# A change to a kernel

A Trainium2 kernel in raw Bass. Each change is traced through the code before it is run; then its result is given, and at the end why.

## The inputs

The reference program's inputs, by name, type and shape:

~~~text
x: float32 [2, 1024, 256]
ctx_1024: float32 [2, 77, 256]
mask_BxS2_if1: int32 [2, 77]
L0_attn_qW: float32 [4, 64, 64]
L0_attn_qb: float32 [4, 64]
L0_attn_kW: float32 [4, 64, 64]
L0_attn_kb: float32 [4, 64]
L0_attn_vW: float32 [4, 64, 64]
L0_attn_vb: float32 [4, 64]
L0_attn_oW: float32 [4, 64, 64]
L0_attn_ob: float32 [4, 64]
L0_attn_J: float32 [256]
L0_xattn_W0: float32 [256, 256]
L0_xattn_W1: float32 [256, 256]
L0_ffn_w1: float32 [8, 256, 1024]
L0_ffn_b1: float32 [8, 1024]
L0_ffn_w2: float32 [8, 1024, 256]
L0_ffn_b2: float32 [8, 256]
L1_attn_A_param: float32 [256]
L1_attn_B_vec: float32 [256]
L1_attn_C_vec: float32 [256]
L1_attn_D_vec: float32 [256]
L1_attn_W_proj: float32 [256, 256]
L1_attn_b_proj: float32 [256]
L1_attn_gamma: float32 [256]
L1_attn_beta: float32 [256]
L1_xattn_Wq: float32 [256, 256]
L1_xattn_bq: float32 [256]
L1_xattn_Wk: float32 [256, 256]
L1_xattn_bk: float32 [256]
L1_xattn_Wv: float32 [256, 256]
L1_xattn_bv: float32 [256]
L1_xattn_Wo: float32 [256, 256]
L1_xattn_bo: float32 [256]
L1_ffn_w_gate: float32 [768, 256]
L1_ffn_w_up: float32 [768, 256]
L1_ffn_w_down: float32 [256, 768]
~~~

## The kernel

This version passes the check below. Parts that the changes do not touch are left out, as marked.

~~~python
from contextlib import ExitStack
import concourse.bass as bass
import numpy as np
from concourse import mybir
F32 = mybir.dt.float32
F16 = mybir.dt.float16
I16 = mybir.dt.int16
U16 = mybir.dt.uint16
I32 = mybir.dt.int32
ACT = mybir.ActivationFunctionType
ALU = mybir.AluOpType
AX = mybir.AxisListType
# ... lines 13 to 24 left out
E, FF = 8, 1024
FT = FF // P
TE = T // E
# ... lines 28 to 39 left out
MEM_X, FFN_X, CONV_X, XA_X, QFF_X = range(0, 5 * G4, G4)
CONV_N = (CONV_X, CONV_X + 1, CONV_X + 2, CONV_X + 4)
XA_N = (CONV_X + 3, XA_X + 1, XA_X + 2, XA_X + 3)
LN_A, LN_B, LN_C, LN_E, LN_F = 0, 8, 8 + G4, 8 + 3 * G4 + E, 9 + 4 * G4 + E
LN_CN = tuple(range(LN_C, LN_C + E - 2)) + (LN_C + E + 2, LN_C + E + 3)
LN_DN = tuple(range(LN_CN[5] + 1, LN_CN[6])) + tuple(range(LN_CN[7] + 1, LN_E))
# ... lines 46 to 66 left out
def decoder(nc, a, out):
    w_kept = nc.dram_tensor("w_kept", (P, 18, D), F32, kind="Internal").ap()
    with ExitStack() as ctx:
        sems = {}
        def sem(name):
            if name not in sems:
                sems[name] = ctx.enter_context(nc.semaphore(name))
            return sems[name]
        WORDS = 53200
        arena = ctx.enter_context(nc.sbuf_tensor("arena", [P, WORDS], F32))
        PS = ctx.enter_context(nc.psum_tensor("banks", [P, 8, 512], F32))
# ... lines 78 to 114 left out
        vecT = keep(E * FT + 6 * KD)
        b1T = vecT[:, 0:E * FT].rearrange("p (e k) -> p e k", e=E)
        convA, convB, convC, convD, bqT, bkT = (vecT[:, E * FT + KD * i:E * FT + KD * i + KD] for i in range(6))
# ... lines 118 to 183 left out
        b2b = mid(E, D)
# ... lines 185 to 239 left out
        def bank(n, dt=F32):
# ... lines 241 to 245 left out
        def _(sp):
# ... lines 247 to 259 left out
            sp.dma_start(vraw[0:E * FT], a["L0_ffn_b1"].rearrange("e (k p) -> (e k) p", p=P)).then_inc(sem("vec_in"), 16)
            for i, w in enumerate(("attn_A_param", "attn_B_vec", "attn_C_vec", "attn_D_vec", "xattn_bq", "xattn_bk")):
                sp.dma_start(vraw[E * FT + KD * i:E * FT + KD * i + KD], a["L1_" + w].rearrange("(k p) -> k p", p=P)).then_inc(sem("vec_in"), 16)
# ... lines 263 to 303 left out
            sp.dma_start(b2b.rearrange("p e d -> p (e d)"), row(a["L0_ffn_b2"].rearrange("e d -> (e d)")).to_broadcast([P, E * D])).then_inc(sem("ffn_b_in"), 16)
# ... lines 305 to 310 left out
            for e in range(4, 8):
                sp.wait_ge(sem("ffn_y_mm"), e - 2)
# ... lines 313 to 323 left out
        def _(pool):
# ... lines 325 to 338 left out
            def ln_power(step, n, at=0):
                pool.wait_ge(sem("ln_stat"), step + 1)
                pool.tensor_scalar(veps[:, at:at + n], mv[:, at:at + n, 1], LN_EPS, None, ALU.add).then_inc(sem("ln_eps"), 1)
                pool.wait_ge(sem("ln_eps"), step + 1)
                pool.tensor_tensor(rstd[:, at:at + n], veps[:, at:at + n], expo[:, at:at + n], ALU.pow).then_inc(sem("ln_rstd"), 1)
# ... lines 344 to 363 left out
                if 3 <= t < TB - 1:
                    low_part(t - 3)
            low_part(TB - 3)
            low_part(TB - 2)
            def late_norm(t):
                pool.wait_ge(sem("qk_biased"), t + 1)
                pool.wait_ge(sem("nrm"), min(t - 1, TB))
                pool.wait_ge(sem("qn"), t - 1)
                qk = qk_sb[t].rearrange("p m c d -> p (m c d)")
                pool.tensor_tensor(sq[t % 2], qk, qk, ALU.mult).then_inc(sem("sq"), 1)
                pool.wait_ge(sem("sq"), t + 1)
                s4 = sq[t % 2].rearrange("p (m c d) -> p m c d", m=2, c=NQ)
                pool.tensor_tensor(s4[:, :, 0:2], s4[:, :, 0:2], s4[:, :, 2:4], ALU.add).then_inc(sem("n2_half"), 1)
                pool.wait_ge(sem("n2_half"), t + 1)
                pool.tensor_tensor(n2[t % 2], s4[:, :, 0], s4[:, :, 1], ALU.add).then_inc(sem("n2"), 1)
            def late_low(t):
                pool.wait_ge(sem("qn"), t + 1)
                u0 = NP * (t // TB)
                src = qn[t % 2].rearrange("p m c d -> p m (c d)").rearrange("p m (u w) -> p m u w", u=NP)
                for m in range(2):
                    hi, lo = (QKH[:, m, u0:u0 + NP, t % TB, part, :] for part in range(2))
                    ins = pool.tensor_tensor(lo, src[:, m], hi, ALU.subtract)
                ins.then_inc(sem("qk_lo"), 1)
            def x_plus_bias(g):
                pool.wait_ge(sem("x_tr"), 4 * g + 4)
                pool.tensor_tensor(X[:, 4 * g:4 * g + 4, :], X[:, 4 * g:4 * g + 4, :],
                                   bq4[:, 3:4, :].to_broadcast([P, 4, D]), ALU.add).then_inc(sem("x_plus_bo"), 1)
            pool.wait_ge(sem("vs"), 1)
            late_norm(TB)
            for t in range(TB, T):
                if t + 1 < T:
                    late_norm(t + 1)
                late_low(t)
                if t in (TB + 2, TB + 4):
                    x_plus_bias((t - TB) // 2 - 1)
            for q in range(8):
                if q < 2:
                    pool.wait_ge(sem("att"), 2 * q + 2)
                    x_plus_bias(2 + q)
                ln_power(LN_A + q, 2, 2 * (q % 2))
            for hop in range(2):
                for g in range(G4):
                    pool.memset(memT[hop][g], 0.0).then_inc(sem("memT_zeroed"), 1)
            for g in range(G4):
                ln_power(LN_B + g, 4, 4 * (g % 2))
            pool.memset(hmask, 1.0).then_inc(sem("l1_mask"), 1)
            pool.wait_ge(sem("l1_mask"), 1)
            pool.affine_select(out=hmask, in_=hmask, compare_op=ALU.is_ge, fill=0.0, base=0,
                               pattern=[[-DH, HC]], channel_multiplier=1).then_inc(sem("l1_mask"), 1)
            pool.wait_ge(sem("l1_mask"), 2)
            pool.affine_select(out=hmask, in_=hmask, compare_op=ALU.is_ge, fill=0.0, base=DH - 1,
                               pattern=[[DH, HC]], channel_multiplier=-1).then_inc(sem("l1_mask"), 1)
            pool.memset(vmask, 1.0).then_inc(sem("l1_mask"), 1)
            pool.wait_ge(sem("l1_mask"), 4)
            for n, (i0, i1) in enumerate(((0, 3), (3, NC5))):
                pool.affine_select(out=vmask[:, i0:i1], in_=vmask[:, i0:i1], compare_op=ALU.is_ge, fill=0.0, base=CHUNK[i0],
                                   pattern=[[P, i1 - i0], [-LC, HC]], channel_multiplier=1).then_inc(sem("l1_mask"), 1)
                pool.wait_ge(sem("l1_mask"), 5 + 2 * n)
                pool.affine_select(out=vmask[:, i0:i1], in_=vmask[:, i0:i1], compare_op=ALU.is_ge, fill=0.0, base=LC - 1 - CHUNK[i0],
                                   pattern=[[-P, i1 - i0], [LC, HC]], channel_multiplier=-1).then_inc(sem("l1_mask"), 1)
            pool.wait_ge(sem("ffn_b_in"), 16)
            pool.wait_ge(sem("l1_kv"), 6)
            for e in range(E):
                pool.wait_ge(sem("xg_tr"), FFN_X + e // 2 + 1)
# ... lines 428 to 434 stand in the diff
            for e in range(E - 2):
                ln_power(LN_CN[e], 2)
                if e in (1, E // 2):
                    g = e // 2 // 2
                    if g == 0:
                        pool.wait_ge(sem("l1_wT"), 4)
                    x_plus_bproj(g)
                    x_plus_beta(g)
# ... lines 443 to 450 stand in the diff
                                   bc1[:, 3:4, :].to_broadcast([P, 4, D]), ALU.add).then_inc(sem("x_plus_box"), 1)
            def weights(n):
                pool.wait_ge(sem("xa_rs"), n + 1)
                pool.tensor_tensor(Ex[n % 4], Ex[n % 4], rdx[:, n % 4, :, None].to_broadcast([P, HC, LC]), ALU.mult).then_inc(sem("xa_w"), 1)
            x_plus_bo(0)
            weights(0)
            weights(1)
# ... lines 458 to 467 stand in the diff
                    x_plus_bo(n // 8 + 1)
            for half in range(2):
                ln_power(LN_E + 3 + half, 2, 2 * half)
            def largest(n, col):
                pool.wait_ge(sem("amax"), n + 1)
                pool.partition_all_reduce(sc[:, col + 10:col + 11], sc[:, col:col + 1], P, MAXABS).then_inc(sem("gmax"), 1)
            largest(0, 3)
            largest(1, 4)
            largest(2, 2)
            largest(3, 6)
            for i, (t, n) in enumerate(FINAL):
                ln_power(LN_F + i, n)
        @block.scalar
        def _(act):
            act.dma_start(Jb, row(a["L0_attn_J"]).to_broadcast([P, D])).then_inc(sem("j_in"), 16)
            act.wait_ge(sem("j_red"), 1)
            act.activation(Jk, Jb, ACT.Sin, accum_out=jred).then_inc(sem("j_sin"), 1)
            act.wait_ge(sem("j_sin"), 1)
            act.activation(ec, jred, ACT.Exp, scale=0.1 / D).then_inc(sem("j_exp"), 1)
            act.wait_ge(sem("quat_w_in"), 16 * 8)
            for c in (1, 3):
                for o in range(NQ):
                    ins = act.activation(Wq4[64:128, c // 2, :, DQ * o:DQ * o + DQ], wraw[64:128, :, c ^ o, :], ACT.Copy, scale=sgn(c, o))
            ins.then_inc(sem("quat_w_upper"), 1)
            def x_evac(t):
                act.wait_ge(sem("x_tr"), t + 1)
                if t >= 2:
                    act.wait_ge(sem("v_mm"), t - 1)
                act.activation(xTs[t % 2], bank(t % 2)[:, 0:KD * P].rearrange("p (k n) -> p k n", k=KD), ACT.Copy).then_inc(sem("xT"), 1)
            def v_evac(t):
                act.wait_ge(sem("v_mm"), t + 1)
                act.activation(VV[:, NP * (t // TB):NP * (t // TB) + NP, t % TB, :],
                               bank(3 + 2 * (t % 2))[:, 0:D].rearrange("p (u w) -> p u w", u=NP), ACT.Copy).then_inc(sem("v_evac"), 1)
            def square(t):
                act.wait_ge(sem("qk_biased"), t + 1)
                if t >= 2:
                    act.wait_ge(sem("n2"), t - 1)
                act.activation(sq[t % 2], qk_sb[t].rearrange("p m c d -> p (m c d)"), ACT.Square).then_inc(sem("sq"), 1)
            def norm(t):
                act.wait_ge(sem("n2"), t + 1)
                if t >= 2:
                    act.wait_ge(sem("qn"), t - 1)
                act.activation(nrm[t % 2].rearrange("p m d -> p (m d)"), n2[t % 2].rearrange("p m d -> p (m d)"), ACT.Sqrt,
                               scale=1.0 / QK_UP ** 2, bias=qeps).then_inc(sem("nrm"), 1)
            def high(t):
                act.wait_ge(sem("qn"), t + 1)
                u0 = NP * (t // TB)
                act.activation(QKH[:, :, u0:u0 + NP, t % TB, 0, :],
                               qn[t % 2].rearrange("p m c d -> p m (c d)").rearrange("p m (u w) -> p m u w", u=NP), ACT.Copy).then_inc(sem("qk_hi"), 1)
            act.wait_ge(sem("const"), 9)
            x_evac(0)
            for t in range(HT):
                if t + 1 < HT:
                    x_evac(t + 1)
                if t == TB:
                    norm(TB - 1)
                if 3 <= t < TB:
                    high(t - 3)
                if t < TB:
                    square(t)
                v_evac(t)
                if 1 <= t < TB:
                    norm(t - 1)
                if t in (TB - 1, TB):
# ... lines 532 to 551 left out
            def xT_evac(n, g, b0=0):
                act.wait_ge(sem("xg_tr"), n + 1)
                act.activation(XT[:, :, 512 * g:512 * g + 512], PS[:, b0:b0 + 2, :], ACT.Copy).then_inc(sem("xgT"), 1)
# ... lines 555 to 563 left out
            for g in range(G4 + 1):
                if g < G4:
                    xT_evac(MEM_X + g, g)
# ... lines 567 to 572 left out
            l1_weight(1)
            for g in range(1, G4):
                mem_evac(0, g)
                mem_exp(1, g - 1)
            mem_exp(1, G4 - 1)
            for n in (2, 3, 4):
                l1_weight(n)
            for g in range(G4):
                mem_evac(1, g)
            for g in range(G4):
                xT_evac(FFN_X + g, g, 2 * (g % 2))
            act.wait_ge(sem("vec_T"), 1)
            act.activation(sc[:, 20:22], convA, ACT.Sigmoid).then_inc(sem("conv_a"), 1)
            act.sem_inc(sem("ffn_h_free"), FT)
            def expert_gelu(e, slot, y_count):
                for f in range(FT):
                    act.wait_ge(sem("ffn_h_mm"), 8 * e + (f | 1) + 1)
                    if f == 0:
                        act.wait_ge(sem("ffn_y_mm"), y_count)
                    act.activation(hT[slot][:, f, :], PS[:, f // 2, 256 * (f % 2):256 * (f % 2) + 256], ACT.Gelu_apprx_tanh,
                                   bias=b1T[:, e, f:f + 1] if isinstance(e, int) else b1T[:, bass.ds(e, 1), f]).then_inc(sem("ffn_h_free"), 1)
            def conv_gelu(n):
                act.wait_ge(sem("conv"), n + 1)
                act.activation(conv_r[n], conv_r[n], ACT.Gelu).then_inc(sem("conv_gelu"), 1)
            with act.Fori(0, E // 2 - 1) as i:
                for s in range(2):
                    expert_gelu(2 * i + s, s, 2 * i + 1)
            conv_gelu(0)
            conv_gelu(1)
            expert_gelu(E - 2, 0, E - 1)
            expert_gelu(E - 1, 1, E - 1)
            xT_evac(CONV_N[2], 2, 6)
            xT_evac(XA_N[0], 0, 6)
            act.activation(sc[:, 39:40], ones, ACT.Exp)
            def q_evac(g):
                for c in range(KD):
                    act.wait_ge(sem("xa_q_mm"), 2 * g + c + 1)
                    if g >= 2:
                        act.wait_ge(sem("xa_s"), 8 * (g - 1))
                    act.activation(qTx[g % 2][:, c, :], bank(6 + c), ACT.Identity, bias=bqT[:, c:c + 1]).then_inc(sem("xa_q"), 1)
            def numer(n):
                act.wait_ge(sem("xa_mn"), n + 1)
                if n >= 4:
                    act.wait_ge(sem("xa_ptr"), n - 3)
                for h in range(HC):
                    ins = act.activation(Ex[n % 4][:, h, :], PS[:, 2 * (n % 2) + h // 4, LC * (h % 4):LC * (h % 4) + LC], ACT.Exp,
                                         scale=-1.0, bias=mxs[:, 8 * (n % 4) + h:8 * (n % 4) + h + 1])
                ins.then_inc(sem("xa_e"), 1)
            def p_evac(n):
                t, k = n // 2, n % 2
                g, j = t // 4, t % 4
                act.wait_ge(sem("xa_ptr"), n + 1)
                if g >= 2 and n % 8 == 0:
                    act.wait_ge(sem("xa_pv"), 2 * (g - 1))
                act.activation(PTx[g % 2][:, NC5 * k:NC5 * k + 4, P * j:P * j + P], bank(4).rearrange("p (c n) -> p c n", c=4), ACT.Copy)
                act.activation(PTx[g % 2][0:2 * REST, NC5 * k + 4, P * j:P * j + P], bank(5)[0:2 * REST, 0:P], ACT.Copy).then_inc(sem("xa_pT"), 1)
            def o_evac(g, k, half=None):
                b0, cols = VALUES_IN[half]
                act.wait_ge(sem("xa_pv"), 2 * g + k + 1 + 2 * (half or 0))
                if g >= 1:
                    act.wait_ge(sem("xa_wo"), 2 * g)
                act.activation(OTx[:, k, cols], bank(b0 + k)[:, cols], ACT.Copy).then_inc(sem("xa_oT"), 1)
            def wq_evac(n):
                act.wait_ge(sem("wq_tr"), n + 1)
# ... lines 637 to 645 stand in the diff
                    wq_evac(i)
                p_evac(n)
                if m == 3 and g + 1 < G4:
                    xT_evac(XA_N[g + 1], g + 1, 6)
                if m == 4 and g + 1 < G4:
                    q_evac(g + 1)
                if n == 4:
                    conv_gelu(2)
                    conv_gelu(3)
                if n + AHEAD < UX:
                    numer(n + AHEAD)
                if m in (1, 2) and g >= 1:
                    o_evac(g - 1, m - 1)
                if n in (UX - 3, UX - 2):
                    o_evac(G4 - 1, n - UX + 3, 0)
            for k in range(KD):
                o_evac(G4 - 1, k, 1)
            wq_evac(3)
            for g in range(G4):
                xT_evac(QFF_X + g, g, 4)
                for n in WQ_LAST[g]:
                    wq_evac(n)
            def g2_magnitude(c):
                act.wait_ge(sem("f_k3"), 1)
                act.activation(gi[:, c, :], GF[:, c, :], ACT.Abs, scale=sc[:, 31:32])
            for n in range(2 * IC * G4):
                g, c = n // IC % G4, n % IC
                act.wait_ge(sem("gu_mm"), n + 1)
                act.activation((GF if n < IC * G4 else UF)[:, c, 512 * g:512 * g + 512], bank(2 + n % 4), ACT.Copy).then_inc(sem("gu"), 1)
                m = n - IC * G4
                c = m // 2
                if m >= 0 and m % 2 == 0 and c < IC:
                    act.wait_ge(sem("f_gi"), c + 1)
                    act.activation(GF[:, c, :], gi[:, c, :], ACT.Sigmoid, scale=sc[:, 25:26]).then_inc(sem("f_sig"), 1)
                if m >= 0 and m % 2 == 1 and c < IC and c not in SI_DVE:
                    act.wait_ge(sem("f_sig"), c + 1)
                    if c >= 2:
                        act.wait_ge(sem("f_p"), c - 1)
                    act.activation(si[c % 2], GF[:, c, :], ACT.Copy, scale=65536.0).then_inc(sem("f_si"), 1)
                if m == 2 * IC - 1:
                    act.wait_ge(sem("f_gi"), IC + 1)
                    act.activation(gate_top[:, IC * G4 + 1:IC * G4 + 2], gate_top16[:, 0:1], ACT.Sigmoid, scale=sc[:, 25:26]).then_inc(sem("f_sig"), 1)
                if G2_AT <= m < G2_AT + IC - 1:
                    g2_magnitude(m - G2_AT)
            for c in range(IC):
                if c == 0:
                    act.wait_ge(sem("f_u_scale"), 1)
                for part in UI_FIRST if c == 0 else (slice(0, T * P),):
                    act.activation(ui[:, c, part], UF[:, c, part], ACT.Abs, scale=sc[:, 26:27]).then_inc(sem("f_ui"), 1)
                if c == IC - 3:
                    g2_magnitude(IC - 1)
            def f_signed(t):
                if t >= 4:
                    act.wait_ge(sem("f_o"), t - 3)
                else:
                    act.wait_ge(sem("f_p"), IC)
                tile = slice(P * t, P * t + P)
                act.activation(g_signed[t % 4], GF[:, :, tile], ACT.Copy, scale=sc[:, 37:38])
                act.activation(u_signed[t % 4], UF[:, :, tile], ACT.Copy, scale=sc[:, 26:27]).then_inc(sem("f_signed"), 1)
            for t in range(4):
                f_signed(t)
            act.wait_ge(sem("magic"), 1)
            for t in range(T):
                act.wait_ge(sem("f_round"), t + 1)
# ... lines 710 to 714 left out
        def _(dve):
# ... lines 716 to 912 left out
            for t in range(HT):
                biased(t)
                if t == 4:
# ... lines 916 to 919 left out
                    dve.tensor_copy(vecT, bank(7)[:, 0:E * FT + 6 * KD]).then_inc(sem("vec_T"), 1)
# ... lines 921 to 998 left out
            dve.sem_inc(sem("ffn_y_free"), 2)
            dve.wait_ge(sem("l1_mask"), 8)
            for c in range(KD):
                dve.wait_ge(sem("l1_k_mm"), 1)
                link(dve.tensor_scalar(kTx, bank(6)[:, D * c:D * c + B * LC], bkT[:, c:c + 1], -DH ** -0.5, ALU.add, ALU.mult))
                for h in range(HC):
                    ins = dve.tensor_scalar(Kbd[:, c, :, h, :], kTx.rearrange("p (b l) -> p b l", b=B), hmask[:, h:h + 1], None, ALU.mult)
                link(ins)
            dve.sem_inc(sem("l1_kv"), 1)
            for n, i in enumerate((4, 0, 1, 2, 3)):
                rows = ROWS[i]
                dve.wait_ge(sem("l1_v_mm"), n + 1)
                for b in range(B):
                    link(dve.tensor_tensor(vtmp.rearrange("p k d -> p (k d)")[0:rows, 0:D], bank(V_BANK[i])[0:rows, D * b:D * b + D], bvb[0:rows], ALU.add))
                    for k in range(KD):
                        ins = dve.tensor_tensor(Vx[0:rows, b, k, i].rearrange("p (h d) -> p h d", h=HC),
                                                vtmp.rearrange("p k d -> p (k d)")[0:rows, P * k:P * k + P].rearrange("p (h d) -> p h d", h=HC),
                                                vmask[0:rows, i, :, None].to_broadcast([rows, HC, DH]), ALU.mult)
                    link(ins)
                dve.sem_inc(sem("l1_kv"), 1)
            dve.wait_ge(sem("conv_a"), 1)
            for k in range(KD):
                dve.memset(Apow[:, k, 0:1], 1.0)
                ins = dve.tensor_tensor_scan(Apow[:, k, 1:L], sc[:, 20 + k:21 + k].to_broadcast([P, L - 1]),
                                             ones.to_broadcast([P, L - 1]), 1.0, ALU.mult, ALU.mult)
            link(ins)
            for k in range(KD):
                ins = dve.tensor_scalar(CBrev[:, k, :], Apow[:, k, ::-1], convC[:, k:k + 1], convB[:, k:k + 1], ALU.mult, ALU.mult)
            link(ins)
            def convolved(n, part):
                b, k = n // 2, n % 2
                xt = XT[:, k, L * b:L * b + L]
                z, r = conv_z[n], conv_r[n]
                if part == 0:
                    dve.wait_ge(sem("xgT"), CONV_N[2 * b + 1] + 1)
                    if k:
                        dve.wait_ge(sem("conv"), n)
                    link(dve.tensor_tensor(z, xt, Apow[:, k, :], ALU.mult))
                    link(dve.tensor_tensor_scan(r, ones.to_broadcast([P, L]), z, 0.0, ALU.mult, ALU.add))
                else:
                    link(dve.tensor_tensor(z, r, CBrev[:, k, :], ALU.mult))
                    dve.scalar_tensor_tensor(r, xt, convD[:, k:k + 1], z, ALU.mult, ALU.add).then_inc(sem("conv"), 1)
            def expert_stats(e, at=0):
                dve.wait_ge(sem("ffn_y_mm"), e + 2)
                dve.wait_ge(sem("x_plus_b2"), e + 1)
                xv = X[:, 2 * e:2 * e + 2, :]
                dve.tensor_tensor(xv, bank(4 + e % 2).rearrange("p (t d) -> p t d", t=2), xv, ALU.add).then_inc(sem("ffn_y_free"), 1)
                dve.wait_ge(sem("ffn_y_free"), e + 3)
                stats((lambda j: X[:, 2 * e + j, :], 2), at).then_inc(sem("ln_stat"), 1)
            def expert_norm(e, at=0):
                dve.wait_ge(sem("ln_rstd"), LN_CN[e] + 1)
                view = lambda j: X[:, 2 * e + j, :]
                normalise(view, view, 2, at).then_inc(sem("ln_c"), 1)
            for e in range(E - 2):
                expert_stats(e)
                expert_norm(e)
                if e in (1, E // 2 - 1):
                    g = e // 2
                    dve.wait_ge(sem("xg_tr"), CONV_N[g] + 1)
                    dve.tensor_copy(XT[:, :, 512 * g:512 * g + 512], PS[:, 6:8, :]).then_inc(sem("xgT"), 1)
                if e == E // 2 - 1:
                    for n in range(KD):
                        convolved(n, 0)
                        convolved(n, 1)
# ... lines 1063 to 1069 stand in the diff
                dve.wait_ge(sem("proj_y"), g + 1)
                stats((lambda j: XB3[g][:, j, :], 4)).then_inc(sem("ln_stat"), 1)
            def conv_affine(g, part):
# ... lines 1073 to 1079 stand in the diff
                        ins = dve.scalar_tensor_tensor(xb, xb, mv[:, j, 0:1], bc1[:, 1, :], ALU.subtract, ALU.mult)
                    else:
                        ins = dve.scalar_tensor_tensor(X[:, 4 * g + j, :], xb, rstd[:, j:j + 1], XG[g][:, j, :], ALU.mult, ALU.add)
                link(ins)
            def x_stats(g):
                stats((lambda j: X[:, 4 * g + j, :], 4)).then_inc(sem("ln_stat"), 1)
            def x_norm(step, g):
                dve.wait_ge(sem("ln_rstd"), step + 1)
                view = lambda j: X[:, 4 * g + j, :]
                return normalise(view, view, 4)
            for g in range(2):
                conv_out(g)
                conv_stats(g)
                conv_affine(g, 0)
                conv_affine(g, 1)
                x_stats(g)
                x_norm(LN_DN[2 * g + 1], g).then_inc(sem("ln_d2"), 1)
            for g in range(2):
                expert_stats(E - 2 + g, 4)
                expert_norm(E - 2 + g, 4)
            def lowest(n):
                dve.wait_ge(sem("xa_s"), n + 1)
                if n >= 4:
                    dve.wait_ge(sem("xa_e"), n - 3)
                dve.tensor_reduce(mxs[:, 8 * (n % 4):8 * (n % 4) + 8].rearrange("p (a h) -> p a h", a=2),
                                  PS[:, 2 * (n % 2):2 * (n % 2) + 2, 0:4 * LC].rearrange("p a (h l) -> p a h l", h=4),
                                  AX.X, ALU.min).then_inc(sem("xa_mn"), 1)
            def denom(n):
                dve.wait_ge(sem("xa_e"), n + 1)
                sums = mxs[:, 32 + 8 * (n % 4):40 + 8 * (n % 4)]
                link(dve.tensor_reduce(sums, Ex[n % 4], AX.X, ALU.add))
                dve.reciprocal(rdx[:, n % 4, :], sums).then_inc(sem("xa_rs"), 1)
            def residual(g, half):
                dve.wait_ge(sem("xa_wo"), 2 * g + half + 1)
                dve.wait_ge(sem("x_plus_box"), g + 1)
                t = 4 * g + 2 * half
                xv = X[:, t:t + 2, :].rearrange("p t d -> p (t d)")
                dve.tensor_tensor(xv, bank(6 + half), xv, ALU.add).then_inc(sem("xa_y"), 1)
            def xa_stats(g):
                dve.wait_ge(sem("xa_y"), 2 * g + 2)
                x_stats(g)
            def xa_half(half):
                t = 4 * (G4 - 1) + 2 * half
                dve.wait_ge(sem("xa_y"), 2 * G4 - 1 + half)
                stats((lambda j: X[:, t + j, :], 2), 2 * half).then_inc(sem("ln_stat"), 1)
            def xa_half_norm(half):
                t = 4 * (G4 - 1) + 2 * half
                dve.wait_ge(sem("ln_rstd"), LN_E + G4 + half)
                view = lambda j: X[:, t + j, :]
                link(normalise(view, view, 2, 2 * half))
                return dve.tensor_reduce(xmax[:, t:t + 2], X[:, t:t + 2, :], AX.X, ALU.max, apply_absolute_value=True)
            def xa_norm(g):
                link(x_norm(LN_E + g, g))
                dve.tensor_reduce(xmax[:, 4 * g:4 * g + 4], X[:, 4 * g:4 * g + 4, :], AX.X, ALU.max,
# ... lines 1134 to 1143 stand in the diff
                       9: lambda: conv_stats(3), 10: lambda: conv_affine(3, 0), 11: lambda: conv_affine(3, 1), 12: lambda: x_stats(3),
                       13: lambda: x_norm(LN_DN[7], 3).then_inc(sem("ln_d2"), 1), 14: lambda: residual(0, 0),
                       15: lambda: residual(0, 1), 17: lambda: xa_stats(0), 18: lambda: xa_norm(0),
                       22: lambda: residual(1, 0), 23: lambda: (residual(1, 1), xa_stats(1)), 24: lambda: xa_norm(1),
                       28: lambda: residual(2, 0), 29: lambda: residual(2, 1), 30: lambda: xa_stats(2), 31: lambda: xa_norm(2)}
            for n in range(UX):
                if n + AHEAD < UX:
                    lowest(n + AHEAD)
                if n + 2 < UX:
                    denom(n + 2)
                between.get(n, lambda: None)()
            residual(G4 - 1, 0)
            xa_half(0)
            residual(G4 - 1, 1)
            xa_half(1)
            xa_half_norm(0)
            xa_half_norm(1).then_inc(sem("ln_e"), 1)
            dve.wait_ge(sem("ln_e"), G4)
            def scale(src, dst, factor):
                link(dve.tensor_scalar(sc[:, dst:dst + 1], sc[:, src:src + 1], factor, None, ALU.mult))
                link(dve.tensor_scalar(sc[:, dst:dst + 1], sc[:, dst:dst + 1], float(np.float32(1) / np.float32(QMAX)), 1e-12, ALU.mult, ALU.max))
                link(dve.reciprocal(sc[:, dst + 2:dst + 3], sc[:, dst:dst + 1]))
            def magnitude(dst, src):
                return dve.tensor_reduce(dst, src, AX.X, ALU.max, apply_absolute_value=True)
            dve.tensor_reduce(sc[:, 0:1], xmax, AX.X, ALU.max).then_inc(sem("x_amax"), 1)
            dve.memset(ones_row[0:1, :], 1.0)
            dve.wait_ge(sem("x_amax_row"), 1)
            dve.tensor_reduce(sc[0:1, 38:39], bank(2)[0:1, 0:P], AX.X, ALU.max).then_inc(sem("x_top"), 1)
            dve.wait_ge(sem("x_top_all"), 1)
            link(dve.tensor_copy(sc[:, 10:11], bank(3)[:, 0:1]))
            scale(10, 20, 1.0)
            for g in range(G4):
                dve.wait_ge(sem("xgT"), QFF_X + g + 1)
                for k in ((slice(0, 1), slice(1, 2)) if g == 0 else (slice(0, KD),)):
                    xt = XT[:, k, 512 * g:512 * g + 512]
                    link(dve.tensor_scalar(xt, xt, sc[:, 22:23], MAGIC, ALU.mult, ALU.add))
                    dve.tensor_scalar(xt, xt, MAGIC, None, ALU.subtract).then_inc(sem("xq"), 1)
            def evacuated(n):
                dve.wait_ge(sem("gu"), n + 1)
                g, c = n // IC % G4, n % IC
                return magnitude(mxs[:, n:n + 1], (GF if n < IC * G4 else UF)[:, c, 512 * g:512 * g + 512])
            for n in range(IC * G4):
                evacuated(n)
                g, c = n // IC, n % IC
                ins = dve.tensor_reduce(gate_top[:, n:n + 1], GF[:, c, 512 * g:512 * g + 512], AX.X, ALU.max)
            link(ins)
            dve.tensor_reduce(sc[:, 3:4], mxs[:, 0:IC * G4], AX.X, ALU.max).then_inc(sem("amax"), 1)
            top, top_sig, top_p = (gate_top[:, IC * G4 + i:IC * G4 + i + 1] for i in range(3))
            dve.tensor_reduce(top, gate_top[:, 0:IC * G4], AX.X, ALU.max)
            dve.wait_ge(sem("gmax"), 1)
            scale(13, 25, sc[:, 20:21])
            link(dve.tensor_scalar(sc[:, 27:28], sc[:, 27:28], sc[:, 20:21], None, ALU.mult))
            for c in range(IC):
                dve.tensor_scalar(gi[:, c, :], GF[:, c, :], sc[:, 27:28], None, ALU.mult).then_inc(sem("f_gi"), 1)
            dve.tensor_scalar(gate_top16[:, 0:1], top, sc[:, 27:28], None, ALU.mult).then_inc(sem("f_gi"), 1)
            def gated(c):
                if c in SI_DVE:
                    dve.wait_ge(sem("f_sig"), c + 1)
                    if c >= 2:
                        dve.wait_ge(sem("f_p"), c - 1)
                    link(dve.tensor_scalar(si[c % 2], GF[:, c, :], 65536.0, 65535.0, ALU.mult, ALU.min))
                else:
                    dve.wait_ge(sem("f_si"), c + 1 - sum(d < c for d in SI_DVE))
                return dve.tensor_tensor_reduce(GF[:, c, :], gi[:, c, :], si[c % 2], -1.0, 0.0, ALU.mult, ALU.max,
# ... lines 1208 to 1266 left out
        def _(pe):
# ... lines 1268 to 1371 left out
            for t in range(HT):
# ... lines 1373 to 1375 left out
                if t == 3:
# ... lines 1377 to 1382 left out
                    nv = E * FT + 6 * KD
# ... lines 1384 to 1440 left out
            def x_group_turn(ready, n, turn, g, b0=0, lag=0):
                pe.wait_ge(sem(ready), n)
                if turn > lag:
                    pe.wait_ge(sem("xgT"), turn - lag)
# ... lines 1445 to 1447 left out
                mm.then_inc(sem("xg_tr"), 1)
# ... lines 1449 to 1459 left out
            def mem_scores(hop, g):
                b = g // 2
                pe.wait_ge(sem("xgT"), MEM_X + g + 1)
# ... lines 1463 to 1501 left out
            pe.wait_ge(sem("xgT"), MEM_X + G4)
# ... lines 1503 to 1540 left out
            pe.wait_ge(sem("xgT"), FFN_X + G4)
# ... lines 1542 to 1551 left out
            def output(e):
# ... lines 1553 to 1560 left out
                                       start=(f == 0), stop=(f == FT - 1))
                mm.then_inc(sem("ffn_y_mm"), 1)
            def projected(g):
                pe.wait_ge(sem("conv_gelu"), 2 * (g // 2) + 2)
                if g == 0:
                    pe.wait_ge(sem("xgT"), CONV_N[1] + 1)
                elif g == 2:
                    pe.wait_ge(sem("xa_q"), 4)
                else:
                    pe.wait_ge(sem("proj_y"), g)
                b0 = 6
                for j in range(4):
                    t = 4 * (g % 2) + j
                    for k in range(KD):
                        mm = pe.matmul(PS[:, b0 + j // 2, D * (j % 2):D * (j % 2) + D], conv_r[2 * (g // 2) + k][:, P * t:P * t + P], WpT[:, k, :],
                                       start=(k == 0), stop=(k == KD - 1))
                mm.then_inc(sem("proj_mm"), 1)
            pe.sem_inc(sem("ffn_y_mm"), 1)
            for e in range(0, E - 2, 2):
                hidden(e)
                if e == 0:
                    context_values(2)
                    context_values(3)
                if e == 2:
                    pe.wait_ge(sem("l1_kv"), 6)
                    x_group_turn("ln_c", 2, CONV_N[0], 0, b0=6)
                if e == E // 2:
                    x_group_turn("ln_c", E // 2, CONV_N[1], 1, b0=6)
                hidden(e + 1)
                output(e)
                output(e + 1)
            def x_turn4(g):
                pe.wait_ge(sem("ln_d2"), g + 1)
                if g == 0:
                    pe.wait_ge(sem("xgT"), XA_N[0])
                else:
                    pe.wait_ge(sem("xa_q"), 2 * g)
                    if g >= 2:
                        pe.wait_ge(sem("xa_oT"), 2 * (g - 1))
                for k in range(KD):
                    for j in range(4):
                        mm = pe.transpose(bank(6 + k)[:, P * j:P * j + P], X[:, 4 * g + j, P * k:P * k + P], ident)
                mm.then_inc(sem("xg_tr"), 1)
            def queries(g):
                pe.wait_ge(sem("xgT"), XA_N[g] + 1)
                for c in range(KD):
                    for k in range(KD):
                        mm = pe.matmul(bank(6 + c), WqT[:, k, P * c:P * c + P], XT[:, k, 512 * g:512 * g + 512], start=(k == 0), stop=(k == KD - 1))
                    mm.then_inc(sem("xa_q_mm"), 1)
            def xa_scores(n):
                t, k = n // 2, n % 2
                g, j = t // 4, t % 4
                if n % 8 == 0:
                    pe.wait_ge(sem("xa_q"), 2 * g + 2)
                if n == 0:
                    pe.wait_ge(sem("proj_y"), 2)
                if n >= 2:
                    pe.wait_ge(sem("xa_e"), n - 1)
                for q in range(2):
                    rows = slice(64 * q, 64 * q + 64)
                    mm = pe.matmul(PS[:, 2 * (n % 2) + q, 0:4 * LC], qTx[g % 2][rows, k, P * j:P * j + P],
                                   Kbd[rows, k, g // 2, 4 * q:4 * q + 4, :].rearrange("p h l -> p (h l)"), start=True, stop=True)
                mm.then_inc(sem("xa_s"), 1)
            def p_turn(n):
                pe.wait_ge(sem("xa_w"), n + 1)
                if n >= 1:
                    pe.wait_ge(sem("xa_pT"), n)
                e = Ex[n % 4].rearrange("p h l -> p (h l)")
                for c, i in enumerate(PAIRED):
                    mm = pe.transpose(PS[0:ROWS[i], 4 + c // 4, P * (c % 4):P * (c % 4) + P], e[:, CHUNK[i]:CHUNK[i] + ROWS[i]], ident)
                mm.then_inc(sem("xa_ptr"), 1)
            def xa_values(g, k, tiles, half=None):
                b0, cols = VALUES_IN[half]
                if half == 1:
                    pe.wait_ge(sem("xa_pT"), UX)
                    pe.wait_ge(sem("xa_e"), UX)
                elif 0 in tiles:
                    pe.wait_ge(sem("xa_pT"), 8 * g + (8 if half is None else 4))
                    if g >= 1:
                        pe.wait_ge(sem("xa_y"), 2 * g - 1 + k)
                    else:
                        pe.wait_ge(sem("proj_y"), G4)
                for c in tiles:
                    i = PAIRED[c]
                    if c < 4:
                        cut = slice(64 * (c % 2), 64 * (c % 2) + 64)
                        pe.matmul(PS[cut, b0 + k, cols], Vx[:, g // 2, k, i, cut], PTx[g % 2][:, NC5 * k + c, cols], start=(c < 2), stop=False)
                    else:
                        mm = pe.matmul(bank(b0 + k)[:, cols], Vx[0:2 * REST, g // 2, k, i], PTx[g % 2][0:2 * REST, NC5 * k + c, cols],
                                       start=False, stop=True)
                if NC5 - 1 in tiles:
                    mm.then_inc(sem("xa_pv"), 1)
            def xa_out(g, half):
                pe.wait_ge(sem("xa_oT"), 2 * g + 2 + (2 * half if g == G4 - 1 else 0))
                if g + 1 < G4:
                    pe.wait_ge(sem("xa_q"), 2 * min(g + 2, G4 - 1) + 2)
                for j in range(2):
                    for k in range(KD):
                        mm = pe.matmul(bank(6 + half)[:, D * j:D * j + D], OTx[:, k, P * (2 * half + j):P * (2 * half + j) + P], WoT[:, k, :],
                                       start=(k == 0), stop=(k == KD - 1))
                mm.then_inc(sem("xa_wo"), 1)
            def wq_turn(n):
                w = MATRICES[n // 3]
                pe.wait_ge(sem(("w_gate_in", "w_up_in", "w_down_in")[w]), 16)
                if n >= 2:
                    pe.wait_ge(sem("wqT"), n - 1)
                else:
                    pe.wait_ge(sem("xa_e"), UX - 1)
                for j in range(4):
                    i = 4 * (n % 3) + j
                    if w < 2:
                        k, c = i // IC, i % IC
                        src = wraw1[:, IC * w + c, P * k:P * k + P]
                    else:
                        c, k = i // KD, i % KD
                        src = wraw1[:, 12:18].rearrange("p (k c) d -> p k (c d)", k=KD)[:, k, P * c:P * c + P]
                    mm = pe.transpose(bank(n % 2)[:, P * j:P * j + P], src, ident)
                mm.then_inc(sem("wq_tr"), 1)
            projected(0)
            hidden(E - 2)
            projected(1)
            hidden(E - 1)
            pe.wait_ge(sem("proj_y"), 2)
            x_group_turn("ln_c", E - 2, CONV_N[2], 2, b0=6)
            output(E - 2)
            x_turn4(0)
            output(E - 1)
            queries(0)
            for n in range(AHEAD):
                xa_scores(n)
                if n == 1:
                    x_group_turn("ln_c", E, CONV_N[3], 3, b0=4)
            for n in range(UX):
                g, m = n // 8, n % 8
# ... lines 1695 to 1735 left out
            for n in range(2 * IC * G4):
# ... lines 1737 to 1739 left out
                if n == 2:
                    pe.wait_ge(sem("xgT"), QFF_X + G4)
# ... lines 1742 to 1776 left out
~~~

## The check

Each version is built for the chip and then run in the instruction-level simulator with its race detector on. The run must end, and the outputs must be finite and agree with the reference within bounds. A version can fail by a data race, a semaphore race, a deadlock, NaN or inf, wrong values, a read of memory that it has not written, or a refusal by the build. The simulator fills memory that was never written with NaN and refuses most reads of bytes that still belong to an earlier tile.

## Change 1, to the kernel above

~~~diff
--- before.py
+++ after.py
@@ -428,7 +428,7 @@
                 pool.tensor_tensor(X[:, 2 * e:2 * e + 2, :], X[:, 2 * e:2 * e + 2, :],
                                    b2b[:, e:e + 1, :].to_broadcast([P, 2, D]), ALU.add).then_inc(sem("x_plus_b2"), 1)
             def x_plus_bproj(g):
-                pool.wait_ge(sem("ln_c"), 2 * g + 2 if g < 2 else E)
+                pool.wait_ge(sem("ln_c"), 2 * g + 2)
                 pool.tensor_tensor(XB3[g], X[:, 4 * g:4 * g + 4, :], bc1[:, 0:1, :].to_broadcast([P, 4, D]), ALU.add).then_inc(sem("x3_plus"), 1)
             def x_plus_beta(g):
                 pool.tensor_tensor(XG[g], X[:, 4 * g:4 * g + 4, :], bc1[:, 2:3, :].to_broadcast([P, 4, D]), ALU.add).then_inc(sem("x3_plus"), 1)
@@ -443,8 +443,11 @@
             for g in range(2):
                 ln_power(LN_DN[2 * g], 4)
                 ln_power(LN_DN[2 * g + 1], 4)
-            for g in range(2):
-                ln_power(LN_CN[E - 2 + g], 2, 4)
+            ln_power(LN_CN[E - 2], 2, 4)
+            pool.wait_ge(sem("ffn_y_mm"), E)
+            x_plus_bproj(2)
+            x_plus_beta(2)
+            ln_power(LN_CN[E - 1], 2, 4)
             def x_plus_bo(g):
                 pool.wait_ge(sem("xg_tr"), XA_N[g] + 1)
                 pool.tensor_tensor(X[:, 4 * g:4 * g + 4, :], X[:, 4 * g:4 * g + 4, :],
@@ -458,10 +461,10 @@
             for n in range(UX):
                 if n + 2 < UX:
                     weights(n + 2)
-                if n in (1, 2):
-                    x_plus_bproj(1 + n)
-                if n in (3, 5):
-                    x_plus_beta(2 + n // 4)
+                if n == 2:
+                    x_plus_bproj(3)
+                if n == 5:
+                    x_plus_beta(3)
                 for step in XA_LN.get(n, ()):
                     ln_power(step, 4)
                 if n % 8 == 4 and n // 8 + 1 < G4:
@@ -637,9 +640,10 @@
                 dst = (wgT, wuT, wdT)[MATRICES[n // 3]].rearrange("p a b -> p (a b)")
                 act.activation(dst[:, 512 * (n % 3):512 * (n % 3) + 512], bank(n % 2), ACT.Copy).then_inc(sem("wqT"), 1)
             q_evac(0)
-            xT_evac(CONV_N[3], 3, 4)
             for n in range(AHEAD):
                 numer(n)
+                if n == 1:
+                    xT_evac(CONV_N[3], 3, 4)
             for n in range(UX):
                 g, m = n // 8, n % 8
                 for i in WQ_AT.get(n, ()):
@@ -1063,7 +1067,7 @@
             def conv_out(g):
                 xb = XB3[g]
                 dve.wait_ge(sem("proj_mm"), g + 1)
-                dve.wait_ge(sem("x3_plus"), (1, 3, 5, 6)[g])
+                dve.wait_ge(sem("x3_plus"), 2 * g + 1)
                 dve.tensor_tensor(xb.rearrange("p t d -> p (t d)"), PS[:, 6:8, :].rearrange("p a b -> p (a b)"),
                                   xb.rearrange("p t d -> p (t d)"), ALU.add).then_inc(sem("proj_y"), 1)
             def conv_stats(g):
@@ -1073,7 +1077,7 @@
                 if part == 0:
                     dve.wait_ge(sem("ln_rstd"), LN_DN[2 * g] + 1)
                 else:
-                    dve.wait_ge(sem("x3_plus"), (2, 4, 7, 8)[g])
+                    dve.wait_ge(sem("x3_plus"), 2 * g + 2)
                 for j in range(4):
                     xb = XB3[g][:, j, :]
                     if part == 0:
@@ -1134,10 +1138,9 @@
                                   apply_absolute_value=True).then_inc(sem("ln_e"), 1)
             for n in range(AHEAD):
                 lowest(n)
-                if n == 1:
-                    convolved(2, 0)
             denom(0)
             denom(1)
+            convolved(2, 0)
             between = {0: lambda: convolved(2, 1), 1: lambda: convolved(3, 0), 2: lambda: convolved(3, 1),
                        5: lambda: (conv_out(2), conv_stats(2)), 6: lambda: (conv_out(3), conv_affine(2, 0)), 7: lambda: (conv_affine(2, 1), x_stats(2)),
                        8: lambda: x_norm(LN_DN[5], 2).then_inc(sem("ln_d2"), 1),
~~~

### Trace

**Step 1. The hunks, in order.**
- `x_plus_bproj`: the `ln_c` threshold becomes `2 * g + 2` for every g.
- Pool: `x_plus_bproj(2)` and `x_plus_beta(2)` move between the last two expert `ln_power` calls, behind `ffn_y_mm >= E`. They write XB3[2] and XG[2] and increment `x3_plus`.
- Pool UX loop: the g=2 calls leave n=1 and n=3. `x_plus_bproj(3)` stays at n=2 and `x_plus_beta(3)` at n=5.
- ACT: `xT_evac(CONV_N[3], 3, 4)` (PSUM banks 4 and 5, XT columns 1536:2048, `xgT`) moves from before `numer(0)` to after `numer(1)`.
- DVE `conv_out` and `conv_affine`: `x3_plus` thresholds become `2g+1` and `2g+2`.
- DVE: `convolved(2, 0)` moves from after `lowest(1)` to after `denom(1)`.

**Step 2. `ln_c` thresholds.** Each `expert_norm(e)` adds one, e in order. g=2 reads X[:, 8:12], experts 4 and 5, so 6 increments are needed and the threshold is 6. For g=3 it is 8 = E, as before. X tiles 8 to 11 are next written by `conv_affine(2, 1)`, which waits for `x3_plus` 6. Both counts hold.

**Step 3. `x3_plus` order.** Pool now issues bproj0, beta0, bproj1, beta1, bproj2, beta2, bproj3, beta3, giving 1 to 8. `conv_out` waits for 1, 3, 5, 7 and `conv_affine` part 1 for 2, 4, 6, 8. Every threshold names its own producer.

**Step 4. Can the new Pool waits block?** `ffn_y_mm` starts at 1 by `pe.sem_inc`, and output(6) brings it to 8 = E. DVE `expert_stats(6)` waits for the same 8 before the `ln_stat` that the preceding `ln_power(LN_CN[6], 2, 4)` needs. Hence both new waits are already met when Pool reaches them. DVE then waits for `ln_power(LN_CN[7])`, which follows two finite adds. No cycle.

**Step 5. Where XB3[2] and XG[2] lie.** Formerly they were written after `weights(3)`, which follows all of `output(E - 1)` through the score chain. Now only output(6) is known complete; output(7) may still read hT[1] and its weights. The allocation lines are left out. The two tiles together are 2048 elements per partition, and one hT slot holds 8 x 256, so the new wait would suit an alias of hT[0]; this cannot be settled from the printed lines and no fault is charged.

**Step 6. The moved ACT evacuation, forward progress.** PE issues `xa_scores(0)`, `xa_scores(1)`, then `x_group_turn("ln_c", E, CONV_N[3], 3, b0=4)`. ACT does numer(0) (`xa_mn` 1) and numer(1) (`xa_mn` 2), fed by scores 0 and 1, then waits for `xg_tr`. Scores 2 waits for `xa_e` 1 and scores 3 for `xa_e` 2, both available before the evacuation. DVE `convolved(2, 0)` waits for `xgT` CONV_N[3]+1 after denom(1), which needs only `xa_e` 2. No deadlock, and the order of `xgT` increments is unchanged: CONV_N[2], XA_N[0], CONV_N[3], XA_N[1].

**Step 7. Who next writes banks 4 and 5?** `p_turn(0)` transposes to `PS[0:ROWS[i], 4 + c // 4, ...]`, that is, banks 4 and 5. Its only printed wait is `xa_w` >= 1, because the `xa_pT` wait starts at n = 1. Question: does `xa_w` 1 imply that ACT has finished reading these banks?

Before the change: `xa_w` 1 comes from weights(0), after `xa_rs` 1 from denom(0), after `xa_e` 1 from numer(0), and numer(0) stood behind the evacuation on ACT's strict FIFO queue. DVE's `convolved(2, 0)` before denom(0) also waited for the evacuation's `xgT`. Two paths closed it.

After the change: numer(0) and numer(1) precede the evacuation, and denom(0) and denom(1) precede `convolved(2, 0)`. Neither `xa_e` 1 nor `xa_rs` 1 says anything about it. Pool's `x_plus_bo(0)` waits for `xg_tr` XA_N[0]+1, an earlier transpose group. Both paths are gone.

**Step 8. Could another PE wait cover it?** The first `xa_e` value behind the evacuation is 3, from numer(2), and it is awaited by scores(4). AHEAD and the PE loop body are left out, so the question is whether scores(4) can stand before p_turn(0).

The printed ACT loop constrains this. q_evac(1) is issued at n = 4, after p_evac(4), which waits for `xa_ptr` 5, that is, p_turn(4). scores(8) waits for `xa_q` 4, which is q_evac(1). Thus PE must issue p_turn(4) before scores(8), or the passing kernel would deadlock.
- With AHEAD = 4, scores(n+4) belongs to trip n, so p_turn(n) must come first. Then p_turn(0) precedes scores(4).
- With AHEAD = 3, scores first in trip 0 is scores(3), waiting for `xa_e` 2 only, from numer(1), still before the evacuation.
- With AHEAD = 2, it is scores(2), with `xa_e` 1.
- AHEAD of 5 or more would put scores(8) in trip 3 or earlier, ahead of p_turn(4), and deadlock.

For any uniform loop, the score waits therefore do not order p_turn(0) after the evacuation. The waits in the last prologue scores reach at most `xa_e` 2 as well. Only a special wait in the unseen loop could close the gap.

**Step 9. The overlap on the machine.** ACT runs numer(0), eight activations, then numer(1), eight more, then reads banks 4 and 5 over all 128 partitions. Meanwhile denom(0) and weights(0) can proceed from numer(0) and the prologue `lowest` calls, and p_turn(0) needs nothing of ACT behind numer(1). PE may write while ACT reads. The Trainium skill's PSUM page says that two engines on one bank and quadrant at once raise a collision, with no arbitration. Late evacuation would also copy probabilities into XT instead of transposed X.

**Step 10. Remaining places.** A middle trip, p_turn(5), waits for `xa_pT` 5, and the final p_turn(UX-1) waits for `xa_pT` UX-1, so later bank reuse is closed. From p_turn(1) on, `xa_pT` 1 comes from p_evac(0), behind the evacuation on ACT. Only p_turn(0) is exposed. `convolved(2, 0)` precedes `convolved(2, 1)` at n = 0, and its `xgT` wait protects the XT read.

**Step 11. Weighing.** The counts and forward progress hold. The aliases of XB3[2] and XG[2] stay unsettled. The strongest finding is the lost order between ACT's read of banks 4 and 5 and PE's `p_turn(0)` write, and it exists on every schedule. The forecast is that the race detector reports this PSUM conflict; the reservation is an unseen wait in the PE loop.

Verdict before the run: it fails with a data race (chance of passing: 12 in 100).

### Result

The version failed with a data race.

~~~text
PsumBankConflict: PSUM bank conflict (core 0): PE WRITE(banks) and the earlier Activation READ(banks) both use PSUM bank 4, partitions 0-31, and nothing orders them: the earlier instruction is Activation instruction #439 and engine PE is only synchronized with Activation instructions through #438.
Prior Instruction I-1796 : ACT Activation wait:S[xg_tr]>=13 out=[dt.float32@arena_set+39232:[[53200, 128], [2048, 2], [1, 512]]] in=[dt.float32@banks_set+2048:[[4096, 128], [1, 1024]], 0, 1, 0] func=ActivationFunctionType.Copy  update:S[xgT]++1
Current Instruction I-7164 :  PE Matmult wait:S[xa_w]>=1 out=[dt.float32@banks_set+2048:[[4096, 128], [1, 128]]] in=[dt.float32@arena_set+4096:[[53200, 128], [1, 128]], dt.float32@arena_set+29504:[[53200, 128], [1, 128]]] start_tensor_calc=True stop_tensor_calc=True is_transpose=True tile_size=(128, 128) tile_position=(0, 0) 
~~~

## Trying a fix

Step 7 found this fault: Activation #439, waiting for `xg_tr` 13, is the moved `xT_evac(CONV_N[3], 3, 4)`. The PE write waiting for `xa_w` 1 is `p_turn(0)`, synchronized only through #438. A repair must make that first turn await the evacuation's own `xgT` increment.

~~~diff
--- before.py
+++ after.py
@@ -1627,4 +1627,6 @@
             def p_turn(n):
                 pe.wait_ge(sem("xa_w"), n + 1)
+                if n == 0:
+                    pe.wait_ge(sem("xgT"), CONV_N[3] + 1)
                 if n >= 1:
                     pe.wait_ge(sem("xa_pT"), n)
~~~

`xgT` 13 is reached by the evacuation itself, so banks 4 and 5 are read before `p_turn(0)` writes. The evacuation needs only transposes and scores issued earlier on PE, so no cycle arises. The next increment, `XA_N[1]`, stands later on ACT, behind `p_evac(3)`. The early `XB3[2]` and `XG[2]` writes already ran before this message without a conflict. A later fault that this one hid remains the main risk. Chance of passing: 88 in 100.

The patched version passed the check.

The patched version passed in the simulator, not on a chip, and the patch cures the fault. It holds that first turn, and what stands behind it on PE's queue, until the evacuation has read the banks; the moves of the change stay. No other place to mend shows. "A repair must make that first turn await" is too strong: `convolved(2, 0)` back ahead of `denom(0)` would also order it. "needs only transposes and scores" leaves out DVE's `lowest(0)`, `lowest(1)` and the `ln_c` wait.

## Why change 1 failed

The Trainium skill's PSUM page gives the rule: accesses of two engines to one bank and quadrant need an order. Before the change, ACT's queue order and DVE's `convolved(2, 0)` ahead of `denom(0)` gave it. A run on a chip could go wrong too (not tried): by that page an overlap is not arbitrated, raises a collision error and can give the reader wrong data.

The trace in hindsight. The forecast was right. Step 7 decided it, listing both lost paths to `xa_w` 1 and the missing wait at n = 0. Recounted: `CONV_N[3]` is 12; the read starts at offset 2048 = 4 x 512 and spans 1024 elements, banks 4 and 5; `scores(4)` waits for `xa_e` 3.

Step 8 rested on the left-out PE loop and AHEAD. The message settles it: no wait before `p_turn(0)` carries PE past #438. Step 5 left the placement of XB3[2] and XG[2] open; the patched version keeps their earlier writes and passes, so the checker finds no fault there. It likewise keeps the order of step 6 and ends without deadlock.

To carry over. When a PSUM evacuation, or a wait for it, is moved later on its engine's queue, find the next writer of those banks and trace whether its waits still imply that the evacuation has completed, especially on a first trip whose reuse wait is skipped.
